# A change to a kernel

A Trainium2 kernel in raw Bass. Each change is traced through the code before it is run; then its result is given, and at the end why.

## The inputs

The reference program's inputs, by name, type and shape:

~~~text
x: float32 [4, 512, 512]
fside_BxS2xS2_0: float32 [4, 512, 512]
ctx_1024: float32 [4, 512, 256]
L0_attn_w_qa: float32 [512, 384]
L0_attn_q_norm_w: float32 [384]
L0_attn_w_qb: float32 [384, 3072]
L0_attn_w_kva: float32 [512, 192]
L0_attn_kv_norm_w: float32 [128]
L0_attn_w_kvb: float32 [128, 4096]
L0_attn_w_o: float32 [2048, 512]
L0_ffn_router_w: float32 [8, 512]
L0_ffn_w1: float32 [8, 512, 128]
L0_ffn_w2: float32 [8, 128, 512]
L0_ffn_w3: float32 [8, 512, 128]
~~~

## The kernel

This version passes the check below. Parts that the changes do not touch are left out, as marked.

~~~python
import concourse.bass as bass
from concourse import mybir
from contextlib import ExitStack
import math
B, L, D = 4, 512, 512
P = 128
TB = L // P
NT = B * TB
DC = D // P
H, DN, DR, DV = 16, 128, 64, 128
QL, KVL = 384, 128
QC = QL // P
AW = QL + KVL + DR
NPAIR = B * H // 2
# ... lines 15 to 20 left out
def decoder_layer(nc, x, fside, ctxw, w_qa, q_norm_w, w_qb, w_kva, kv_norm_w, w_kvb, w_o,
                  router_w, w1, w2, w3, rope_tab, out):
    fp32, fp16, bf16, u32 = mybir.dt.float32, mybir.dt.float16, mybir.dt.bfloat16, mybir.dt.uint32
# ... lines 24 to 26 left out
    def sem(name):
        return es.enter_context(nc.semaphore(name))
    def at(t, off, n):
        return t[:, off:off + n] if isinstance(off, int) else t[:, bass.ds(off, n)]
    x1_dram = nc.dram_tensor("x_after_attention", (B, L, D), fp32, kind="Internal").ap()
    with es:
        ident16 = es.enter_context(nc.sbuf_tensor("ident16", [P, P], fp16))
        identb = es.enter_context(nc.sbuf_tensor("identb", [P, P], bf16))
        identf = es.enter_context(nc.sbuf_tensor("identf", [P, P], fp32))
        maskb = es.enter_context(nc.sbuf_tensor("maskb", [P, P], bf16))
        scal = es.enter_context(nc.sbuf_tensor("scal", [P, 40], fp32))
        banks = [es.enter_context(nc.psum_tensor(f"bank{i}", [P, 512], fp32)) for i in range(8)]
# ... lines 39 to 52 left out
        ARENA = 52400
        arena = es.enter_context(nc.sbuf_tensor("arena", [P, ARENA], fp32))
        place = [0]
        def take(cols, dt=fp32):
            words = cols if dt in (fp32, u32) else (cols + 1) // 2
            a = arena[:, place[0]:place[0] + words]
            place[0] += words
            assert place[0] <= ARENA, place
            return a if dt == fp32 else a.bitcast(dt)
        WA = take(2 * DC * AW, fp16)
        WQ = take(2 * QC * H * DN, fp16)
# ... lines 64 to 81 stand in the diff
        take(CT_N + CN_N + KR_N, fp16)
# ... lines 83 to 89 stand in the diff
        CF = take(QL + KVL)
        CH = take(2 * (QL + KVL), fp16)
        KF = take(2 * DR)
        KN = take(3 * P, fp16)
# ... lines 94 to 101 left out
        square_out = take(QL + KVL, fp16)
        SO = arena[:, early_free:early_free + H * D]
        place[0] = fixed
        SB = take(QC * H * (DN + DR))
        SK = take(H * (DN + DV))
        HB = take(2 * 2 * QC * DN, fp16)
        HK = take(2 * 2 * 2 * P, fp16)
        assert place[0] <= XA_AT
        place[0] = XA_AT + TB * D
        SA = take(DC * AW)
        HO = take(2 * 2 * D, fp16)
        HBT = take(2 * 2 * QC * P, fp16)
        HKT = take(2 * 2 * 2 * P, fp16)
        assert place[0] <= prepared
        const_made = sem("const_made")
        tab_in = sem("tab_in")
        wa_in, wb_in, wk_in, wo_in, nw_in = (sem(n) for n in ("wa_in", "wb_in", "wk_in", "wo_in", "nw_in"))
        normed = sem("normed")
        amax_done, amax_all, units = sem("amax_done"), sem("amax_all"), sem("units")
        wa_hi, wa_lo = sem("wa_hi"), sem("wa_lo")
        hw_hi, hw_lo = sem("hw_hi"), sem("hw_lo")
        ho_hi, ho_lo = sem("ho_hi"), sem("ho_lo")
        hw_t, hw_teb, hw_tek = sem("hw_t"), sem("hw_teb"), sem("hw_tek")
        hw_q, hw_o = sem("hw_q"), sem("hw_o")
        hw_qh, hw_ql, hw_oh, hw_ol = sem("hw_qh"), sem("hw_ql"), sem("hw_oh"), sem("hw_ol")
        dve_set = sem("dve_set")
        xt_in, ln_stat, ln_agg, ln_var, ln_rstd, xn_made, xn_hi, xn_lo = (
            sem(n) for n in ("xt_in", "ln_stat", "ln_agg", "ln_var", "ln_rstd", "xn_made", "xn_hi", "xn_lo"))
        xn_t, xn_te, qa_mm, kv_mm, sq_done, sv_made, srq_made = (
            sem(n) for n in ("xn_t", "xn_te", "qa_mm", "kv_mm", "sq_done", "sv_made", "srq_made"))
        cf_made, ch_hi, ch_lo, kr_own, kr_made, cn_made, ct_t, kr_t, ct_te, kr_te = (
            sem(n) for n in ("cf_made", "ch_hi", "ch_lo", "kr_own", "kr_made", "cn_made", "ct_t", "kr_t", "ct_te", "kr_te"))
        srq_pow = sem("srq_pow")
        s_mm, s_max, s_bias, s_exp, s_rc, s_hi, s_lo = (
            sem(n) for n in ("s_mm", "s_max", "s_bias", "s_exp", "s_rc", "s_hi", "s_lo"))
# ... lines 137 to 144 stand in the diff
        bank16 = [b_[:, :].bitcast(fp16) for b_ in banks]
        bankb = [b_[:, :].bitcast(bf16) for b_ in banks]
        def place_of(par):
            if isinstance(par, int):
                return ODD_AT if par else EVEN_AT
            return ((par + 1) & 1) * (EVEN_AT - ODD_AT) + ODD_AT
        def rows_of(par, first, n, rows, tile):
            v = at(arena16, place_of(par) + first, n).rearrange("p (a q) -> p a q", a=rows)
            return v[:, :, tile * P:(tile + 1) * P] if isinstance(tile, int) else v[:, :, bass.ds(tile * P, P)]
        def part_ct(par, tile):
            return rows_of(par, 0, CT_N, 2 * (QC + 1), tile)
        def part_cn(par, tile):
            return rows_of(par, CT_N, CN_N, 2, tile)
        def part_kr(par, tile):
            return rows_of(par, CT_N + CN_N, KR_N, 3, tile)
        def ct(par, hl, chunk, tok, n):
            return at(arena16, place_of(par) + ((hl * 4 + chunk) * L + tok), n)
        def cn(par, hl, tile):
            return at(arena16, place_of(par) + (CT_N + (hl * TB + tile) * P), P)
        def kr(par, kind, tok, n):
            return at(arena16, place_of(par) + (CT_N + CN_N + kind * L + tok), n)
        def wq(hl, chunk, head):
            return at(WQ, (hl * QC + chunk) * H * DN + head * DN, DN)
        def wr(hl, chunk, pair):
            return at(WR, (hl * QC + chunk) * H * DR + pair * 2 * DR, 2 * DR)
        def wo(hl, head):
            return at(WO, head * (2 * D) + hl * D, D)
        def ot(gpar, hl, head, tok, n):
            return at(OT, gpar * (2 * GH * L) + head * L + (hl * GH) * L + tok, n)
        def qn(h, hl, tok, n):
            return QN[:, (h * 2 + hl) * L + tok:(h * 2 + hl) * L + tok + n]
        def qr(par, kind, tok, n):
            return QR[:, (par * 3 + kind) * L + tok:(par * 3 + kind) * L + tok + n]
        def pt(hp, hl, kt, q, n):
            o = ((hp * TB + kt) * 2 + hl) * L + q
# ... lines 180 to 184 left out
            return PF[:, k * (k + 1) // 2 * P:(k + 1) * (k + 2) // 2 * P]
        def ph(k):
# ... lines 187 to 208 stand in the diff
        def started(q):
            return not (isinstance(q, int) and q < 0)
        XALL_AT = XA_AT - (B - 1) * TB * D
        XALL = arena[:, XALL_AT:XALL_AT + NT * D]
        place[0] = 0
# ... lines 214 to 216 left out
        assert place[0] <= early_free
        W3S = take(E * D)
        W1B, W3B, W2B = (take(E * D, bf16) for _ in range(3))
        moe = place[0]
# ... lines 221 to 223 left out
        assert place[0] <= XALL_AT
        place[0] = XALL_AT + NT * D
# ... lines 226 to 229 left out
        QXT = [take(DC * L, bf16) for _ in range(2)]
        QWT = [take(DC * L, bf16) for _ in range(2)]
# ... lines 232 to 244 left out
        place[0] = moe
# ... lines 246 to 255 left out
        (wf_in, wc_in, w1_in, w3_in, w2_in, rw_in, w_cast) = (
            sem(n) for n in ("wf_in", "wc_in", "w1_in", "w3_in", "w2_in", "rw_in", "w_cast"))
        x_in = [sem(f"x_in{b}") for b in range(B - 1)]
        late_const = sem("late_const")
        q_stat, q_agg, q_var, q_rstd, q_norm = (sem(n) for n in ("q_stat", "q_agg", "q_var", "q_rstd", "q_norm"))
        c_t, c_max, c_own, c_pow, c_diag, c_bc = (sem(n) for n in ("c_t", "c_max", "c_own", "c_pow", "c_diag", "c_bc"))
        x_q, x_t, x_te, w_q, w_t, w_te = (sem(n) for n in ("x_q", "x_t", "x_te", "w_q", "w_t", "w_te"))
        qx_r, qw_r, v_diag, v_bc, v_own, l_mm, l_out = (
            sem(n) for n in ("qx_r", "qw_r", "v_diag", "v_bc", "v_own", "l_mm", "l_out"))
        w_row, s_row, w_scaled, qx_c, qw_c, x_own, w_own = (
            sem(n) for n in ("w_row", "s_row", "w_scaled", "qx_c", "qw_c", "x_own", "w_own"))
        act_s, act_m, wsb_made, x2_made = sem("act_s"), sem("act_m"), sem("wsb_made"), sem("x2_made")
        rt_t, rt_made = sem("rt_t"), sem("rt_made")
        m_stat, m_agg, m_var, m_rstd, m_norm, m_t, m_t32, m_tb = (
            sem(n) for n in ("m_stat", "m_agg", "m_var", "m_rstd", "m_norm", "m_t", "m_t32", "m_tb"))
        m_sc, m_own, m_dz, m_ez, m_w = (sem(n) for n in ("m_sc", "m_own", "m_dz", "m_ez", "m_w"))
        m_x, m_silu, m_h, m_ht, m_hte, m_y, m_out, y_out = (
            sem(n) for n in ("m_x", "m_silu", "m_h", "m_ht", "m_hte", "m_y", "m_out", "y_out"))
# ... lines 274 to 280 left out
        def load_weights(sp, u, l, b, after=None):
# ... lines 282 to 287 left out
        def first_weights(sp):
            sp.wait_ge(qn_mm, 2 * NPAIR)
# ... lines 290 to 292 left out
        def later_sync(sp):
# ... lines 294 to 296 left out
            sp.wait_ge(y_added, NPAIR)
# ... lines 298 to 312 left out
            sp.wait_ge(y_out, 16 * NT)
        def later_pool(pool):
            pool.wait_ge(y_added, NPAIR)
# ... lines 316 to 328 left out
            with pool.Fori(0, B // 2) as r:
# ... lines 330 to 347 left out
                pool.tensor_tensor(X, X, HF[0], ALU.add).then_inc(x2_made, 1)
# ... lines 349 to 367 left out
        def later_act(act):
            act.preload_act_table_set("silu_and_others")
            act.wait_ge(y_added, NPAIR)
            act.wait_ge(w1_in, DC * 16)
            act.activation(W1B, W1S, ACT.Copy).then_inc(w_cast, 1)
            act.wait_ge(w3_in, DC * 16)
            act.activation(W3B, W3S, ACT.Copy).then_inc(w_cast, 1)
# ... lines 375 to 385 left out
            def transposed(r, l, u, kind):
# ... lines 387 to 389 left out
                for t in range(TB):
                    act.wait_ge(tr, li * TB + t + 1)
                    act.activation(dst[u].rearrange("p (c q) -> p c q", c=DC)[:, 0:c, t * P:(t + 1) * P],
                                   bankb[4 * u + t % 2][:, 0:wid].rearrange("p (c q) -> p c q", c=c),
                                   ACT.Copy).then_inc(te, 1)
            def output_scales(r, l, u):
                act.wait_ge(w_row, layer_of(r, l, u) + 1)
                act.activation(WSB[u], banks[4 * u + 2][:, :], ACT.Copy).then_inc(wsb_made, 1)
# ... lines 398 to 402 left out
            with act.Fori(0, B // 2) as r:
                for l in range(2):
                    for u in range(2):
                        wid, li = LIN[l][0], layer_of(r, l, u)
                        act.wait_ge(v_bc, li * 2 + 2)
                        act.activation(WSB[u][:, 0:wid], banks[4 * u + 3][:, 0:wid], ACT.Copy).then_inc(s_row, 1)
# ... lines 409 to 423 left out
            act.activation(W2B, W1S, ACT.Copy).then_inc(w_cast, 1)
            def front(n):
                act.wait_ge(m_t, n + 1)
                act.activation(XTB, banks[0][:, :], ACT.Copy).then_inc(m_tb, 1)
                act.activation(XT32, banks[0][:, :], ACT.Copy).then_inc(m_t32, 1)
# ... lines 429 to 433 left out
            def evac(n):
                act.wait_ge(m_ht, n + 1)
                act.activation(MHT, bankb[6], ACT.Copy).then_inc(m_hte, 1)
# ... lines 437 to 446 left out
        def later_dve(dve):
# ... lines 448 to 501 left out
            def quantise(r, l, u, kind):
# ... lines 503 to 519 left out
                for t in range(TB):
                    dve.tensor_scalar(d3[:, t, 0:wid], d3[:, t, 0:wid], iv[:, t:t + 1], ROUND,
                                      ALU.mult, ALU.add).then_inc(made, 1)
# ... lines 523 to 533 left out
            def outputs(r, l, u):
# ... lines 535 to 542 left out
                if l == 1 and u == 1:
                    dve.wait_ge(l_out, li * TB + TB)
                    X = at(XALL, batch_of(r, u) * TB * D, TB * D)
                    dve.tensor_tensor(X, X, HF[u], ALU.add).then_inc(x2_made, 1)
# ... lines 547 to 570 left out
            def stats(n):
# ... lines 572 to 576 left out
                dve.tensor_scalar(meps, mmv[:, 1:2], 1e-5, None, ALU.add).then_inc(m_var, 1)
            def apply(n):
# ... lines 579 to 581 left out
                dve.tensor_scalar(MXT, xall(n), mmv[:, 0:1], mrs, ALU.subtract, ALU.mult).then_inc(m_norm, 1)
# ... lines 583 to 585 left out
            def route(n):
# ... lines 587 to 591 left out
                dve.tensor_tensor(DZ, MX[:, 1:2], MX[:, 0:1], ALU.subtract).then_inc(m_dz, 1)
# ... lines 593 to 601 left out
                dve.tensor_tensor(WV, WV, WV2, ALU.add).then_inc(m_w, 1)
# ... lines 603 to 614 left out
            def add_out(n):
                dve.wait_ge(m_y, n + 1)
                dve.tensor_tensor(xall(n), banks[7][:, :], xall(n), ALU.add).then_inc(m_out, 1)
# ... lines 618 to 638 left out
        def later_pe(pe):
# ... lines 640 to 755 left out
            with pe.Fori(1, NT - 1) as n:
# ... lines 757 to 761 left out
            up(NT - 1)
            down(NT - 2)
            hidden_t(NT - 1)
            down(NT - 1)
        block = es.enter_context(nc.Block())
        @block.sync
        def _(sp):
            def load_xa(b):
                src = x[b] if isinstance(b, int) else x[bass.ds(b, 1)].rearrange("a l n -> (a l) n")
# ... lines 771 to 775 left out
                         w_kva.rearrange("(c p) n -> p c n", p=P)).then_inc(wa_in, 16)
            load_xa(0)
# ... lines 778 to 784 stand in the diff
                         w_o.rearrange("(h p) n -> p h n", p=P)).then_inc(wo_in, 16)
            def load_xt(n):
                if not (isinstance(n, int) and n == TB):
                    sp.wait_ge(xn_made, n)
                xf = x.rearrange("b l n -> (b l) n")
                src = xf[n * P:(n + 1) * P, :] if isinstance(n, int) else xf[bass.ds(n * P, P), :]
                sp.dma_start(XT, src).then_inc(xt_in, 16)
            def store_xa(b):
                sp.wait_ge(y_added, 8 * b + 8)
                dst = x1_dram[b] if isinstance(b, int) else x1_dram[bass.ds(b, 1)].rearrange("a l n -> (a l) n")
# ... lines 795 to 799 left out
            def turn_probs(i, g):
                Hd, k = 2 * i + (g >> 2), g & 3
                sp.wait_ge(s_lo, 8 * i + g + 1)
# ... lines 803 to 822 stand in the diff
                        if g == 3:
                            store_xa(i // 8 - 1)
                        if g == 7:
                            reload_xa(i // 8)
                    if i == NPAIR - 1 and g == 3:
# ... lines 828 to 830 left out
        def _(pool):
# ... lines 832 to 834 left out
            for t, fill in ((ident16, 1.0), (identb, 1.0), (identf, 1.0)):
# ... lines 836 to 839 left out
            for t in (ident16, identb, identf):
# ... lines 841 to 849 left out
                pool.tensor_tensor(srq, sv, half[:, 0:2], ALU.pow).then_inc(srq_pow, 1)
            def bias(G, g):
                pool.wait_ge(s_max, G + 1)
# ... lines 853 to 874 stand in the diff
                        if g == 3:
                            prep_norm(prep[0])
# ... lines 877 to 879 left out
            for n in range(TB):
                if n + 1 < TB:
                    prep_rstd(n + 1)
# ... lines 883 to 891 stand in the diff
            act.preload_act_table_set("exp_and_others")
            def split_head(h, hp):
                if not (isinstance(h, int) and h < 2):
                    act.wait_ge(hw_t, 2 * h - 2)
                B3 = SB.rearrange("p (c h n) -> p c h n", c=QC, h=H)
                src = B3[:, :, h:h + 1, :] if isinstance(h, int) else B3[:, :, bass.ds(h, 1), :]
                src = src.rearrange("p c a n -> p c (a n)")
                act.activation(HB[:, hp * 768:hp * 768 + 384].rearrange("p (c n) -> p c n", c=QC),
                               src[:, :, 0:DN], ACT.Copy, scale=ainv[:, 3:4])
                R3 = WR[:, 0:QC * H * DR].rearrange("p (c n) -> p c n", c=QC)
                dst = R3[:, :, h * DR:(h + 1) * DR] if isinstance(h, int) else R3[:, :, bass.ds(h * DR, DR)]
                act.activation(dst, src[:, :, DN:DN + DR], ACT.Copy, scale=ainv[:, 3:4])
                for kv in range(2):
                    last = act.activation(HK[:, hp * 512 + kv * 256:hp * 512 + kv * 256 + P],
                                          at(SK, h * 256 + kv * P, P), ACT.Copy, scale=ainv[:, 1 + kv:2 + kv])
                last.then_inc(hw_hi, 1)
            def split_out(h, hp):
                if not (isinstance(h, int) and h < 2):
                    act.wait_ge(hw_o, h - 1)
                act.activation(HO[:, hp * 1024:hp * 1024 + D], at(SO, h * D, D), ACT.Copy,
                               scale=ainv[:, 4:5]).then_inc(ho_hi, 1)
            def transposed(h, hp):
                act.wait_ge(hw_t, 2 * h + 2)
                act.activation(HKT[:, hp * 512:(hp + 1) * 512], bank16[1 + 4 * hp][:, 0:512], ACT.Copy).then_inc(hw_tek, 1)
            def head_products(h, hp):
                act.wait_ge(hw_q, h + 1)
                q3 = WQ[:, 0:QC * H * DN].rearrange("p (c n) -> p c n", c=QC)
                act.activation(q3[:, :, bass.ds(h * DN, DN)], banks[2 + 4 * hp][:, 0:384].rearrange("p (c n) -> p c n", c=QC),
                               ACT.Copy).then_inc(hw_qh, 1)
                act.wait_ge(hw_o, h + 1)
                act.activation(wo(0, h), banks[3 + 4 * hp][:, :], ACT.Copy).then_inc(hw_oh, 1)
# ... lines 923 to 939 left out
            def prep_hi(n):
# ... lines 941 to 943 left out
                act.activation(XH[:, 0:D], XN, ACT.Copy).then_inc(xn_hi, 1)
            def prep_te(n, bank=P_BANK):
                act.wait_ge(xn_t, n + 1)
                act.activation(XNT, bank16[bank][:, :], ACT.Copy).then_inc(xn_te, 1)
# ... lines 948 to 953 left out
            def prep_scale(n):
                act.wait_ge(srq_made, n + 1)
                if not (isinstance(n, int) and n == 0):
                    act.wait_ge(ch_lo, n)
                act.activation(CF[:, 0:QL], banks[P_BANK][:, 0:QL], ACT.Copy, scale=srq[:, 0:1])
                act.activation(CF[:, QL:QL + KVL], banks[Y_BANK][:, 0:KVL], ACT.Copy,
                               scale=srq[:, 1:2]).then_inc(cf_made, 1)
            def prep_cn(n, par, tile):
                act.wait_ge(ch_lo, n + 1)
                act.activation(part_cn(par, tile), CH.rearrange("p (l c) -> p l c", l=2)[:, :, QL:QL + KVL],
                               ACT.Copy).then_inc(cn_made, 1)
            def exps(G, g):
# ... lines 966 to 968 left out
                if not (isinstance(G, int) and G < 4):
# ... lines 970 to 972 left out
            def out_hi(Hd, gpar, slot):
                act.wait_ge(pv_mm, Hd + 1)
                act.activation(ot(gpar, 0, slot, 0, L), banks[O_BANK][:, :], ACT.Copy).then_inc(o_hi, 1)
# ... lines 976 to 988 stand in the diff
                    if g == 5 and not first:
                        Hd = 2 * i - 1
                        out_hi(Hd, (Hd >> 3) & 1, Hd & 7)
                    if g == 0 and not first:
                        Hd = 2 * i - 2
                        out_hi(Hd, (Hd >> 3) & 1, Hd & 7)
                    if g == 2:
                        qn_hi_(2 * i + 1, 1)
                    if g == 6 and not last:
                        qn_hi_(2 * i + 2, 0)
                    exps(G + g, g)
                    if prep is not None and (j, g) == (0, 4):
                        prep_scale(prep[0])
                    if prep is not None and j == 0:
                        if g == 0:
                            prep_hi(prep[0])
                        if g == 1:
                            prep_te(prep[0])
                        if g == 3:
# ... lines 1008 to 1019 stand in the diff
                prep_squares(n)
# ... lines 1021 to 1024 left out
                if n < QC:
                    act.wait_ge(wb_in, 16)
                    act.wait_ge(nw_in, 32)
# ... lines 1028 to 1036 stand in the diff
        @block.vector
        def _(dve):
# ... lines 1039 to 1043 left out
            def units_of_latents():
# ... lines 1045 to 1055 left out
                dve.scalar_tensor_tensor(out=WA[:, DC * AW:2 * DC * AW], in0=SA, scalar=ainv[:, 0:1],
                                         in1=WA[:, 0:DC * AW], op0=ALU.mult, op1=ALU.subtract).then_inc(wa_lo, 1)
# ... lines 1058 to 1082 left out
            def split_out(h, hp):
                dve.wait_ge(ho_hi, h + 1)
                o = hp * 1024
                dve.scalar_tensor_tensor(out=HO[:, o + D:o + 2 * D], in0=at(SO, h * D, D), scalar=ainv[:, 4:5],
                                         in1=HO[:, o:o + D], op0=ALU.mult, op1=ALU.subtract).then_inc(ho_lo, 1)
# ... lines 1088 to 1090 left out
            def head_products(h, hp):
# ... lines 1092 to 1094 left out
                dve.tensor_tensor(q3l[:, :, bass.ds(h * DN, DN)], banks[2 + 4 * hp][:, 0:384].rearrange("p (c n) -> p c n", c=QC),
                                  q3[:, :, bass.ds(h * DN, DN)], ALU.subtract).then_inc(hw_ql, 1)
                dve.wait_ge(hw_oh, h + 1)
                dve.tensor_tensor(wo(1, h), banks[3 + 4 * hp][:, :], wo(0, h), ALU.subtract).then_inc(hw_ol, 1)
# ... lines 1099 to 1115 left out
            def prep_ln(n):
                if isinstance(n, int) and n < TB:
# ... lines 1118 to 1127 left out
                dve.tensor_scalar(veps, mv[:, 1:2], 1e-5, None, ALU.add).then_inc(ln_var, 1)
            def prep_xn(n):
                dve.wait_ge(ln_rstd, n + 1)
                src = XA[:, n * D:(n + 1) * D] if isinstance(n, int) and n < TB else XT
                dve.tensor_scalar(XN, src, mv[:, 0:1], rstd, ALU.subtract, ALU.mult).then_inc(xn_made, 1)
            def prep_lo(n):
                dve.wait_ge(xn_hi, n + 1)
                dve.tensor_tensor(XH[:, D:2 * D], XN, XH[:, 0:D], ALU.subtract).then_inc(xn_lo, 1)
            def prep_var(n):
                dve.wait_ge(sq_done, n + 1)
                dve.tensor_scalar(sv[:, 0:1], ssq[:, 0:1], ua2[:, 0:1], 1e-6, ALU.mult, ALU.add)
                dve.tensor_scalar(sv[:, 1:2], ssq[:, 1:2], ua2[:, 1:2], 1e-6, ALU.mult, ALU.add).then_inc(sv_made, 1)
            def prep_srq(n):
                dve.wait_ge(srq_pow, n + 1)
                dve.tensor_scalar(srq, srq, amx[:, 0:1], None, ALU.mult).then_inc(srq_made, 1)
# ... lines 1143 to 1151 stand in the diff
                dve.tensor_tensor(KF[:, DR:DR + 32], ps[:, KVL + 32:KVL + 64], sin0, ALU.mult)
                dve.tensor_tensor(KF[:, DR + 32:DR + 64], ps[:, KVL:KVL + 32], sin1, ALU.mult).then_inc(kr_own, 1)
            def prep_rope_sum(n):
                dve.wait_ge(kr_own, 4 * n + 1)
                dve.tensor_tensor(KF[:, 0:DR], KF[:, 0:DR], KF[:, DR:2 * DR], ALU.add).then_inc(kr_own, 1)
# ... lines 1157 to 1163 left out
                dve.tensor_tensor(KN[:, DR:P], KF[:, DR:2 * DR], KN[:, 0:DR], ALU.subtract).then_inc(kr_made, 1)
            def prep_split(n):
                dve.wait_ge(cf_made, n + 1)
                if not (isinstance(n, int) and n == 0):
# ... lines 1168 to 1171 left out
                dve.tensor_tensor(CH[:, 512:1024], CF, CH[:, 0:512], ALU.subtract).then_inc(ch_lo, 1)
            def prep_out(n, par, tile, bank=P_BANK):
                dve.wait_ge(ct_t, n + 1)
                dve.tensor_copy(part_ct(par, tile), bank16[bank].rearrange("p (a q) -> p a q", a=8))\
                    .then_inc(ct_te, 1)
                dve.wait_ge(kr_t, n + 1)
                dve.tensor_copy(part_kr(par, tile), bank16[R_BANK][:, 0:3 * P].rearrange("p (a q) -> p a q", a=3))\
                    .then_inc(kr_te, 1)
            def row_max(G, g):
                n = ((g & 3) + 1) * P
                dve.wait_ge(s_mm, G + 1)
# ... lines 1183 to 1190 left out
            def probs_hi(i, g):
                k, G = g & 3, 8 * i + g
                dve.wait_ge(s_r4, G + 1)
                if not (isinstance(i, int) and i == 0 and g < 4):
# ... lines 1195 to 1197 left out
            def probs_lo(G, g):
                k = g & 3
                dve.wait_ge(s_hi, G + 1)
                dve.scalar_tensor_tensor(out=ph_part(k, 1), in0=pf(k).rearrange("p (t c) -> p t c", c=P),
                                         scalar=R4[:, k:k + 1], in1=ph_part(k, 0), op0=ALU.mult,
                                         op1=ALU.subtract).then_inc(s_lo, 1)
            def out_lo(Hd, gpar, slot):
                dve.wait_ge(o_hi, Hd + 1)
                dve.tensor_tensor(ot(gpar, 1, slot, 0, L), banks[O_BANK][:, :], ot(gpar, 0, slot, 0, L),
                                  ALU.subtract).then_inc(o_lo, 1)
            def qn_lo_(Hd, h):
                dve.wait_ge(qn_hi, Hd + 1)
                dve.tensor_tensor(qn(h, 1, 0, L), banks[Q_BANK][:, :], qn(h, 0, 0, L), ALU.subtract).then_inc(qn_lo, 1)
            def rotate(i):
# ... lines 1212 to 1227 stand in the diff
                xa = at(XA, (q & 3) * D, D)
                dve.scalar_tensor_tensor(out=xa, in0=banks[Y_BANK][:, :], scalar=sc_y, in1=xa, op0=ALU.mult,
                                         op1=ALU.add).then_inc(y_added, 1)
            def pair(i, j, first=False, last=False, prep=None):
                G = 8 * i
                for g in range(8):
                    row_max(G + g, g)
                    if g > 0:
                        row_scale(G + g - 1, g - 1)
                    elif not first:
                        row_scale(G - 1, 7)
                    if g == 2:
                        qn_lo_(2 * i + 1, 1)
                    if g == 4 and not last:
                        rotate(i + 1)
                    if g == 5 and not first:
                        Hd = 2 * i - 1
                        out_lo(Hd, (Hd >> 3) & 1, Hd & 7)
                    if g == 6 and not last:
                        qn_lo_(2 * i + 2, 0)
                    if prep is not None and j == 0:
                        if g == 0:
                            prep_ln(prep[0])
                        if g == 1:
                            prep_lo(prep[0])
                    if g > 0:
                        probs_hi(i, g - 1)
                        probs_lo(G + g - 1, g - 1)
                    elif not first:
                        probs_hi(i - 1, 7)
                        probs_lo(G - 1, 7)
                    if prep is not None and j == 0:
                        if g == 0:
                            prep_xn(prep[0])
                        if g == 3:
                            prep_var(prep[0])
                            prep_rope(prep[0], prep[2])
                            prep_srq(prep[0])
                            prep_rope_sum(prep[0])
                        if g == 5:
                            prep_split(prep[0])
                    if g == 0 and not first:
                        Hd = 2 * i - 2
                        out_lo(Hd, (Hd >> 3) & 1, Hd & 7)
                    if prep is not None and j == 1 and g == 1:
                        prep_out(*prep)
                    if (j, g) in ADD and started(i - ADD[j, g]):
                        add_y(i - ADD[j, g])
# ... lines 1276 to 1285 left out
            k3 = SK.rearrange("p (h n) -> p h n", h=H)
            dve.tensor_reduce(amax[:, 1:2], k3[:, :, 0:DN], AX.XY, ALU.max, apply_absolute_value=True)
# ... lines 1288 to 1294 stand in the diff
                    prep_xn(n + 1)
                    prep_lo(n + 1)
# ... lines 1297 to 1305 left out
            own(last)
            dve.tensor_reduce(amax[:, 3:4], amaxq, AX.X, ALU.max)
# ... lines 1308 to 1316 stand in the diff
            out_lo(2 * NPAIR - 2, 1, GH - 2)
            out_lo(2 * NPAIR - 1, 1, GH - 1)
            for q in range(NPAIR - 5, NPAIR):
# ... lines 1320 to 1322 left out
        def _(pe):
            pe.wait_ge(const_made, 12)
            def transpose_head(h, hp):
                pe.wait_ge(hw_lo, h + 1)
                if not (isinstance(h, int) and h < 2):
# ... lines 1328 to 1337 left out
            def multiply_head(h, hp):
                pe.wait_ge(hw_teb, h + 1)
                pe.wait_ge(hw_tek, h + 1)
                if not (isinstance(h, int) and h < 2):
# ... lines 1342 to 1344 left out
                for r in range(QC):
# ... lines 1346 to 1354 left out
            def all_heads():
# ... lines 1356 to 1359 left out
                with pe.Fori(1, H // 2 - 1) as hh:
# ... lines 1361 to 1363 left out
                with pe.Fori(H // 2 - 1, H // 2) as hh:
# ... lines 1365 to 1372 left out
            def prep_mm(n):
                pe.wait_ge(xn_te, n + 1)
                for lo, wid, bank, done in ((0, QL, P_BANK, qa_mm), (QL, KVL + DR, Y_BANK, kv_mm)):
                    k = 0
                    for c in range(DC):
                        for a, b in TRI:
# ... lines 1379 to 1383 left out
            def prep_t2(n, i=None, bank=P_BANK):
                pe.wait_ge(ch_lo, n + 1)
                for a in range(8):
                    last = pe.transpose(bank16[bank][:, a * P:(a + 1) * P], CH[:, a * P:(a + 1) * P], ident16[:, :])
# ... lines 1388 to 1393 stand in the diff
                                        ident16[:, :])
                last.then_inc(kr_t, 1)
            def rope_mm(i, prep=None):
                if prep is not None:
# ... lines 1398 to 1413 stand in the diff
                    pe.wait_ge(qn_lo, Hd)
                k = 0
                for c in range(QC):
                    for a, b in TRI:
                        last = pe.matmul(banks[Q_BANK][:, :], wq(a, c, (i & 7) * 2 + h), ct(bp, b, c, 0, L),
                                         start=(k == 0), stop=(k == 3 * QC - 1))
                        k += 1
                last.then_inc(qn_mm, 1)
            def scores(i, j, g):
                h, k, bp = g >> 2, g & 3, (i >> 3) & 1
                n, bank = (k + 1) * P, banks[S_BANKS[g % 3]]
# ... lines 1425 to 1431 stand in the diff
                q = k * P
                pe.matmul(bank[:, 0:n], qn(h, 0, q, P), ct(bp, 0, QC, 0, n), start=True, stop=False)
                pe.matmul(bank[:, 0:n], qn(h, 0, q, P), ct(bp, 1, QC, 0, n), start=False, stop=False)
                pe.matmul(bank[:, 0:n], qn(h, 1, q, P), ct(bp, 0, QC, 0, n), start=False, stop=False)
                pe.matmul(bank[:, 0:n], qr(j, h, q, P), kr(bp, 0, 0, n), start=False, stop=False)
                pe.matmul(bank[:, 0:n], qr(j, 2, q, P), kr(bp, 1 + h, 0, n), start=False, stop=False)
                pe.matmul(bank[:, q:n], identb[:, :], maskb[:, :], start=False, stop=True).then_inc(s_mm, 1)
            def values(i, h):
                Hd, bp = 2 * i + h, (i >> 3) & 1
# ... lines 1441 to 1443 left out
                if not (isinstance(i, int) and i == 0 and h == 0):
                    pe.wait_ge(o_lo, Hd)
                for kt in range(TB):
                    for n, (a, b) in enumerate(TRI):
                        last = pe.matmul(banks[O_BANK][:, kt * P:L], cn(bp, a, kt), pt(h, b, kt, kt * P, L - kt * P),
                                         start=(kt == 0 and n == 0), stop=(kt == TB - 1 and n == 2))
                last.then_inc(pv_mm, 1)
            def project(q, heads, prep=None):
                gp = (q >> 2) & 1
                if heads[0] == 0:
                    pe.wait_ge(o_lo, 8 * (q >> 2) + 8)
                    if not (isinstance(q, int) and q == 0):
# ... lines 1456 to 1458 left out
                for k in heads:
                    for n, (a, b) in enumerate(TRI):
# ... lines 1461 to 1464 left out
            def pair(i, j, first=False, last=False, prep=None):
                for g in range(8):
                    scores(i, j, g)
                    if prep is not None and j == 1 and g == 0:
                        prep_t2(prep[0], i)
                    if prep is not None and j == 0:
                        if g == 2:
                            if started(i - 5):
                                pe.wait_ge(y_added, i - 4)
                            prep_mm(prep[0])
                    if g == 1:
                        nope_mm(i, 1)
                        if prep is not None and j == 0:
                            prep_t(prep[0])
                    if g == 4 and not first:
                        values(i - 1, 1)
                    if not last:
                        if g == 3:
                            rope_mm(i + 1, prep if j == 1 else None)
                        if g == 5:
                            nope_mm(i + 1, 0)
                    if g == 7:
                        values(i, 0)
                    if (j, g) in PROJECT:
                        back, heads = PROJECT[j, g]
                        if started(i - back):
                            project(i - back, heads, prep if j == 0 else None)
# ... lines 1492 to 1497 stand in the diff
                if n:
                    pe.wait_ge(ct_te, n)
                    pe.wait_ge(kr_te, n)
# ... lines 1501 to 1513 stand in the diff
                project(q, range(GH))
            later_pe(pe)
def rope_table():
# ... lines 1517 to 1522 left out
    ang = np.outer(np.arange(L, dtype=np.float32), inv).astype(np.float32)
    scale = 0.1 * math.log(factor) + 1.0
    c, s = np.cos(ang) * scale, np.sin(ang) * scale
# ... lines 1526 to 1546 left out
~~~

## The check

Each version is built for the chip and then run in the instruction-level simulator with its race detector on. The run must end, and the outputs must be finite and agree with the reference within bounds. A version can fail by a data race, a semaphore race, a deadlock, NaN or inf, wrong values, a read of memory that it has not written, or a refusal by the build. The simulator fills memory that was never written with NaN and refuses most reads of bytes that still belong to an earlier tile.

## Change 1, to the kernel above

~~~diff
--- before.py
+++ after.py
@@ -64,18 +64,19 @@
         WR = take(2 * QC * H * DR, fp16)
         early_free = place[0]
         WO = take(2 * H * D, fp16)
-        ROPE = take(2 * TB * 2 * DR)
+        ROPE = take(2 * TB * DR)
+        COST, SINT = take(L), take(L)
         fixed = place[0]
         OT = take(2 * 2 * GH * L, fp16)
         CT_N, CN_N, KR_N = 2 * (QC + 1) * L, 2 * TB * KVL, 3 * L
         ODD_AT = 2 * place[0]
         take(CT_N + CN_N + KR_N, fp16)
-        RT1, RT2 = take(TB * 2 * DR), take(TB * 2 * DR)
+        RT1 = take(L)
         PF = take(10 * P)
         PH = take(20 * P, fp16)
         XA_AT = place[0]
         XA = take(TB * D)
-        RHL = take(3 * L, fp16)
+        RSW = take(L)
         PT = take(2 * 2 * TB * L, fp16)
         prepared = place[0]
         EVEN_AT = 2 * place[0]
@@ -83,7 +84,9 @@
         arena16 = arena[:, :].bitcast(fp16)
         XT = take(D)
         QN = take(2 * 2 * L, fp16)
+        QR_AT = place[0]
         QR = take(2 * 3 * L, fp16)
+        ROPEF = arena[:, QR_AT:QR_AT + 2 * TB * 2 * DR]
         XN = take(D)
         XH = take(2 * D, fp16)
         XNT = take(2 * D, fp16)
@@ -137,8 +140,9 @@
         pt_in = [sem(f"pt_in{k}") for k in range(TB)]
         s_r4 = sem("s_r4")
         pv_mm, o_hi, o_lo, qn_mm, qn_hi, qn_lo = (sem(n) for n in ("pv_mm", "o_hi", "o_lo", "qn_mm", "qn_hi", "qn_lo"))
-        r_mm, r_rot, r_sum, r_hi, r_split, r_in = (
-            sem(n) for n in ("r_mm", "r_rot", "r_sum", "r_hi", "r_split", "r_in"))
+        r_mm, r_swap, r_rot, r_sin, r_sum, r_hi, r_split = (
+            sem(n) for n in ("r_mm", "r_swap", "r_rot", "r_sin", "r_sum", "r_hi", "r_split"))
+        tab_t, tab_made = sem("tab_t"), sem("tab_made")
         y_mm, y_added, xa_in, xa_out = sem("y_mm"), sem("y_added"), sem("xa_in"), sem("xa_out")
         TRI = ((0, 0), (0, 1), (1, 0))
         S_BANKS, T_BANK, O_BANK, Y_BANK, Q_BANK, R_BANK, P_BANK = (0, 1, 2), 2, 3, 4, 5, 6, 7
@@ -187,22 +191,11 @@
             return PH[:, k * (k + 1) * P:(k + 1) * (k + 2) * P]
         def ph_part(k, hl):
             return ph(k).rearrange("p (t l c) -> p t l c", l=2, c=P)[:, :, hl, :]
-        def walk(eng, pair):
-            def prep_of(d):
-                n = d + TB
-                return n, (n >> 2) & 1, n & 3
-            for d in range(3):
-                for j in range(2):
-                    pair(2 * d + j, j, first=(d + j == 0), prep=prep_of(d))
-            with eng.Fori(3, 12) as d:
-                prep = prep_of(d)
-                for j in range(2):
-                    pair(d * 2 + j, j, prep=prep)
-            with eng.Fori(12, 15) as d:
-                for j in range(2):
-                    pair(d * 2 + j, j)
-            for j in range(2):
-                pair(30 + j, j, last=(j == 1))
+        def walk(pair):
+            for i in range(NPAIR):
+                n = i // 2 + TB
+                pair(i, i & 1, first=(i == 0), last=(i == NPAIR - 1),
+                     prep=(n, (n >> 2) & 1, n & 3) if n < NT else None)
         PROJECT = {(0, 6): (4, range(0, 4)), (1, 0): (5, range(4, 6)), (1, 2): (5, range(6, 8)),
                    (1, 5): (4, range(0, 1)), (1, 6): (4, range(1, 5)), (0, 0): (5, range(5, 8))}
         ADD = {(1, 3): 5, (0, 1): 5}
@@ -778,7 +771,9 @@
             sp.dma_start(qnw, q_norm_w.rearrange("(c p) -> p c", p=P), allow_slow_non_contiguous=True).then_inc(nw_in, 16)
             sp.dma_start(knw, kv_norm_w.rearrange("(c p) -> p c", p=P), allow_slow_non_contiguous=True).then_inc(nw_in, 16)
             sp.dma_start(SK, w_kvb).then_inc(wk_in, 16)
-            sp.dma_start(ROPE, rope_tab).then_inc(tab_in, 16)
+            sp.dma_start(ROPE.rearrange("p (a d) -> p a d", d=DR),
+                         rope_tab.rearrange("p (a h d) -> p a h d", h=2, d=DR)[:, :, 0, :]).then_inc(tab_in, 16)
+            sp.dma_start(ROPEF, rope_tab).then_inc(tab_in, 16)
             sp.dma_start(SB.rearrange("p (c n) -> p c n", c=QC),
                          w_qb.rearrange("(c p) n -> p c n", p=P)).then_inc(wb_in, 16)
             sp.dma_start(SO.rearrange("p (h n) -> p h n", h=H),
@@ -803,20 +798,10 @@
                 if k == 0 and Hd >= 2:
                     sp.wait_ge(pv_mm, Hd - 1)
                 sp.dma_start_transpose(pt_blocks(g >> 2, k), ph(k)).then_inc(pt_in[k], 16)
-            def turn_queries(i):
-                sp.wait_ge(r_split, i + 1)
-                if i >= 2:
-                    sp.wait_ge(s_mm, 8 * i - 8)
-                par = i & 1
-                sp.dma_start_transpose(QR[:, par * 1536:(par + 1) * 1536].rearrange("p (t q) -> p t q", t=12),
-                                       RHL).then_inc(r_in, 16)
             load_xt(TB)
-            turn_queries(0)
             for i in range(NPAIR):
                 for g in range(8):
                     turn_probs(i, g)
-                    if g == 4 and i + 1 < NPAIR:
-                        turn_queries(i + 1)
                     if g == 3 and i % 2 == 0 and i // 2 + 5 < NT:
                         load_xt(i // 2 + 5)
                     if i % 8 == 4 and i >= 12:
@@ -853,22 +838,26 @@
                 k = g & 3
                 pool.tensor_tensor(NB[:, k:k + 1], NEGM[:, k:k + 1], sc_exp, ALU.mult).then_inc(s_bias, 1)
             def rope_sum(i):
+                pool.wait_ge(r_swap, i + 1)
+                pool.tensor_tensor(RSW, RSW, SINT, ALU.mult).then_inc(r_sin, 1)
                 pool.wait_ge(r_rot, i + 1)
-                pool.tensor_tensor(RT1, RT1, RT2, ALU.add).then_inc(r_sum, 1)
-            def rope_split(i):
+                pool.wait_ge(r_sin, i + 1)
+                pool.tensor_tensor(RT1, RT1, RSW, ALU.add).then_inc(r_sum, 1)
+            def rope_split(i, par):
                 pool.wait_ge(r_hi, i + 1)
-                low = RHL[:, 2 * L:3 * L].rearrange("p (t h d) -> p h t d", h=2, d=DR)
-                whole = RT1.rearrange("p (h t d) -> p h t d", h=2, d=DR)
-                high = RHL[:, 0:2 * L].rearrange("p (h t k d) -> p h t k d", h=2, t=TB, k=2)
-                pool.tensor_tensor(low, whole, high[:, :, :, 0, :], ALU.subtract).then_inc(r_split, 1)
+                for h in range(2):
+                    a, o = h * DR, (par * 3 + h) * L
+                    last = pool.tensor_tensor(QR[a:a + DR, (par * 3 + 2) * L:(par * 3 + 3) * L], RT1[a:a + DR, :],
+                                              QR[a:a + DR, o:o + L], ALU.subtract)
+                last.then_inc(r_split, 1)
             def pair(i, j, first=False, last=False, prep=None):
                 for g in range(8):
                     bias(8 * i + g, g)
                     if not last:
                         if g == 4:
                             rope_sum(i + 1)
-                        if g == 5:
-                            rope_split(i + 1)
+                        if g == 6:
+                            rope_split(i + 1, 1 - j)
                     if prep is not None and j == 0:
                         if g == 0:
                             prep_rstd(prep[0])
@@ -883,9 +872,10 @@
                 prep_norm(n)
             pool.wait_ge(amax_done, 2)
             pool.partition_all_reduce(amx[:, 3:5], amax[:, 3:5], P, RMAX).then_inc(amax_all, 1)
+            pool.wait_ge(tab_made, 2)
             rope_sum(0)
-            rope_split(0)
-            walk(pool, pair)
+            rope_split(0, 0)
+            walk(pair)
             later_pool(pool)
         @block.scalar
         def _(act):
@@ -976,13 +966,21 @@
             def qn_hi_(Hd, h):
                 act.wait_ge(qn_mm, Hd + 1)
                 act.activation(qn(h, 0, 0, L), banks[Q_BANK][:, :], ACT.Copy).then_inc(qn_hi, 1)
-            def rope_hi(i):
+            def rope_swap(i):
+                act.wait_ge(r_mm, i + 1)
+                if i > 0:
+                    act.wait_ge(r_sum, i)
+                for a in range(0, P, 64):
+                    for o in (0, 32):
+                        last = act.activation(RSW[a + o:a + o + 32, :], banks[R_BANK][a + 32 - o:a + 64 - o, :], ACT.Copy)
+                last.then_inc(r_swap, 1)
+            def rope_hi(i, par):
                 act.wait_ge(r_sum, i + 1)
-                if not (isinstance(i, int) and i == 0):
-                    act.wait_ge(r_in, 16 * i)
-                v = RHL[:, 0:2 * L].rearrange("p (a k d) -> p a k d", k=2, d=DR)
-                act.activation(v[:, :, 1, :], RT1.rearrange("p (a d) -> p a d", d=DR), ACT.Copy)
-                act.activation(v[:, :, 0, :], RT1.rearrange("p (a d) -> p a d", d=DR), ACT.Copy).then_inc(r_hi, 1)
+                for h in range(2):
+                    o = (par * 3 + h) * L
+                    for a in range(0, P, DR):
+                        last = act.activation(QR[a:a + DR, o:o + L], RT1[h * DR:(h + 1) * DR, :], ACT.Copy)
+                last.then_inc(r_hi, 1)
             def pair(i, j, first=False, last=False, prep=None):
                 G = 8 * i
                 for g in range(8):
@@ -1008,12 +1006,17 @@
                             prep_squares(prep[0])
                         if g == 7:
                             prep_cn(*prep)
-                    if g == 4 and not last:
-                        rope_hi(i + 1)
+                    if g == 3 and not last:
+                        rope_swap(i + 1)
+                    if g == 5 and not last:
+                        rope_hi(i + 1, 1 - j)
             prep_hi(0)
             act.wait_ge(units, 1)
             act.activation(WA[:, 0:DC * AW], SA, ACT.Copy, scale=ainv[:, 0:1]).then_inc(wa_hi, 1)
             prep_te(0, T_BANK)
+            act.wait_ge(tab_t, 1)
+            act.activation(COST, banks[0][:, :], ACT.Copy).then_inc(tab_made, 1)
+            act.activation(SINT, banks[1][:, :], ACT.Copy).then_inc(tab_made, 1)
             for n in range(TB):
                 if n + 1 < TB:
                     prep_hi(n + 1)
@@ -1028,9 +1031,10 @@
                     w = SB[:, n * 3072:(n + 1) * 3072]
                     act.activation(w, w, ACT.Copy, scale=qnw[:, n:n + 1]).then_inc(normed, 1)
             all_heads()
-            rope_hi(0)
+            rope_swap(0)
+            rope_hi(0, 0)
             qn_hi_(0, 0)
-            walk(act, pair)
+            walk(pair)
             out_hi(2 * NPAIR - 2, 1, GH - 2)
             out_hi(2 * NPAIR - 1, 1, GH - 1)
             later_act(act)
@@ -1143,9 +1147,9 @@
             def prep_rope(n, tile):
                 ps = banks[Y_BANK]
                 dve.wait_ge(sq_done, n + 1)
-                cos = at(ROPE, tile * 2 * DR, DR)
-                sin0 = at(ROPE, (TB + tile) * 2 * DR, DR // 2)
-                sin1 = at(ROPE, (TB + tile) * 2 * DR + DR // 2, DR // 2)
+                cos = at(ROPE, tile * DR, DR)
+                sin0 = at(ROPE, (TB + tile) * DR, DR // 2)
+                sin1 = at(ROPE, (TB + tile) * DR + DR // 2, DR // 2)
                 if not (isinstance(n, int) and n == 0):
                     dve.wait_ge(kr_t, n)
                 dve.tensor_tensor(KF[:, 0:DR], ps[:, KVL:KVL + DR], cos, ALU.mult)
@@ -1212,16 +1216,7 @@
                 dve.wait_ge(r_mm, i + 1)
                 if not (isinstance(i, int) and i == 0):
                     dve.wait_ge(r_split, i)
-                q, (c, s) = banks[R_BANK][:, :], (ROPE[:, 0:512], ROPE[:, 512:1024])
-                by_tile, by_head = "p (t h d) -> p t h d", "p (h t d) -> p t h d"
-                dve.tensor_tensor(RT1.rearrange(by_head, h=2, d=DR), q.rearrange(by_tile, h=2, d=DR),
-                                  c.rearrange(by_tile, h=2, d=DR), ALU.mult)
-                by_tile, by_head = "p (t h k d) -> p t h k d", "p (h t k d) -> p t h k d"
-                q4, s4 = (a.rearrange(by_tile, h=2, k=2, d=DR // 2) for a in (q, s))
-                t4 = RT2.rearrange(by_head, h=2, k=2, d=DR // 2)
-                dve.tensor_tensor(t4[:, :, :, 0, :], q4[:, :, :, 1, :], s4[:, :, :, 0, :], ALU.mult)
-                dve.tensor_tensor(t4[:, :, :, 1, :], q4[:, :, :, 0, :], s4[:, :, :, 1, :], ALU.mult)\
-                    .then_inc(r_rot, 1)
+                dve.tensor_tensor(RT1, banks[R_BANK][:, :], COST, ALU.mult).then_inc(r_rot, 1)
             def add_y(q):
                 dve.wait_ge(y_mm, q + 1)
                 dve.wait_ge(xa_in, 16 * (q >> 3) + 16)
@@ -1288,7 +1283,7 @@
             dve.tensor_reduce(amax[:, 2:3], k3[:, :, DN:DN + DV], AX.XY, ALU.max, apply_absolute_value=True)\
                 .then_inc(amax_done, 1)
             units_of_latents()
-            dve.wait_ge(tab_in, 16)
+            dve.wait_ge(tab_in, 32)
             for n in range(TB):
                 if n + 1 < TB:
                     prep_ln(n + 1)
@@ -1308,9 +1303,10 @@
             dve.wait_ge(wo_in, 16)
             largest(amax[:, 4:5], SO).then_inc(amax_done, 1)
             all_heads()
+            dve.wait_ge(tab_made, 2)
             rotate(0)
             qn_lo_(0, 0)
-            walk(dve, pair)
+            walk(pair)
             row_scale(8 * NPAIR - 1, 7)
             probs_hi(NPAIR - 1, 7)
             probs_lo(8 * NPAIR - 1, 7)
@@ -1388,6 +1384,7 @@
                 last.then_inc(ct_t, 1)
                 pe.wait_ge(kr_made, n + 1)
                 if i is not None:
+                    pe.wait_ge(r_swap, i + 1)
                     pe.wait_ge(r_rot, i + 1)
                 for a in range(3):
                     last = pe.transpose(bank16[R_BANK][:, a * P:(a + 1) * P], KN[:, a * P:(a + 1) * P],
@@ -1398,16 +1395,22 @@
                     pe.wait_ge(kr_te, prep[0] + 1)
                 bp = (i >> 3) & 1
                 pe.wait_ge(ct_te, 4 * (i >> 3) + 4)
-                if not (isinstance(i, int) and i == 0):
+                if i > 0:
+                    pe.wait_ge(r_swap, i)
                     pe.wait_ge(r_rot, i)
-                for t in range(TB):
-                    k = 0
-                    for c in range(QC):
-                        for a, b in TRI:
-                            last = pe.matmul(banks[R_BANK][:, t * P:(t + 1) * P], ct(bp, a, c, t * P, P),
-                                             wr(b, c, i & 7), start=(k == 0), stop=(k == 3 * QC - 1))
-                            k += 1
+                k = 0
+                for c in range(QC):
+                    for a, b in TRI:
+                        last = pe.matmul(banks[R_BANK][:, :], wr(b, c, i & 7), ct(bp, a, c, 0, L),
+                                         start=(k == 0), stop=(k == 3 * QC - 1))
+                        k += 1
                 last.then_inc(r_mm, 1)
+            def rope_tables():
+                pe.wait_ge(tab_in, 32)
+                for n in range(2 * TB):
+                    last = pe.transpose(banks[n // TB][:, n % TB * P:(n % TB + 1) * P], ROPEF[:, n * P:(n + 1) * P],
+                                        identf[:, :])
+                last.then_inc(tab_t, 1)
             def nope_mm(i, h):
                 bp, Hd = (i >> 3) & 1, 2 * i + h
                 if not (isinstance(i, int) and i == 0 and h == 0):
@@ -1425,7 +1428,8 @@
                 if k == 0:
                     pe.wait_ge(qn_lo, 2 * i + h + 1)
                 if g == 0:
-                    pe.wait_ge(r_in, 16 * i + 16)
+                    pe.wait_ge(r_hi, i + 1)
+                    pe.wait_ge(r_split, i + 1)
                     pe.wait_ge(kr_te, 4 * (i >> 3) + 4)
                 if not (isinstance(i, int) and i == 0 and g < 3):
                     pe.wait_ge(s_exp, 8 * i + (g - 2 if g >= 3 else (-1, 0, -2)[g]))
@@ -1492,6 +1496,7 @@
             prep_t(0, T_BANK)
             pe.wait_ge(wa_lo, 1)
             prep_mm(0)
+            rope_tables()
             for n in range(TB):
                 if n + 1 < TB:
                     prep_t(n + 1, T_BANK)
@@ -1501,13 +1506,14 @@
                 prep_t2(n, None, O_BANK)
                 if n + 1 < TB:
                     prep_mm(n + 1)
+            pe.wait_ge(tab_made, 2)
             all_heads()
             pe.wait_ge(hw_ql, H)
             pe.wait_ge(hw_ol, H)
             pe.wait_ge(kr_te, TB)
             rope_mm(0)
             nope_mm(0, 0)
-            walk(pe, pair)
+            walk(pair)
             values(NPAIR - 1, 1)
             project(NPAIR - 5, range(5, GH))
             for q in range(NPAIR - 4, NPAIR):
~~~

### Trace

1. The diff, in order:
- Space: ROPE shrinks to 512 words; COST and SINT (512 each) are new. RT1 becomes [128,512], RT2 goes, and RSW replaces RHL. ROPEF overlays QR.
- Semaphores: r_in goes; r_swap, r_sin, tab_t and tab_made come.
- `walk` is unrolled over 32 pairs.
- Sync: two DMAs raise tab_in; `turn_queries` goes.
- Pool: `rope_sum` multiplies RSW by SINT, then adds; `rope_split` writes QR.
- ACT: `rope_swap` reads R_BANK; `rope_hi` writes QR; COST and SINT are copied from banks 0 and 1.
- DVE: `rotate` becomes one multiply out of R_BANK; the ROPE indices are halved; the tab_in wait is 32.
- PE: `rope_mm` produces transposed queries; `rope_tables` is new; waits change.

2. Space. Up to `fixed` the change is -512+1024 = +512 words, and RT1/RT2 give back 512, so XA_AT is unmoved. The staging overlay takes SB 9216 + SK 4096 + HB 768 + HK 512 = 14592 words. From `fixed` to XA_AT there are OT 8192 + parts 3328 + RT1 512 + PF 1280 + PH 1280 = 14592, so `assert place[0] <= XA_AT` holds with equality. The second overlay is SA 2304 + HO 1024 + HBT 768 + HKT 512 = 4608, against RSW 512 + PT 4096 = 4608, again equal. The later total falls by 256 words. Both asserts hold.

3. Overlays in time. RT1 lies at `fixed`+11520, inside SK (9216 to 13312). Its first writer, `rotate(0)`, waits `r_mm`, and PE reaches `rope_mm(0)` only after `pe.wait_ge(hw_ql, H)` and `hw_ol, H`, when the SK heads are finished. RSW lies on SA; `rope_swap(0)` waits the same r_mm, long after wa_lo. ROPEF takes 1024 of QR's 1536 words; PE reads it before `tab_t`, ACT waits tab_t before it ever writes QR, and Pool waits `tab_made, 2`. These close.

4. Table values. rope_tab viewed as (a h d) has eight 128-column blocks. Transposes n = 0..3 fill bank 0 and n = 4..7 fill bank 1, fp32 in and fp32 out, with identf ready by `const_made, 12`. COST and SINT therefore have rows (h,d) and columns token. ROPE keeps h = 0 only, and `prep_rope` indexes `tile * DR` and `(TB + tile) * DR`, which matches. Both consumers of the DMAs wait for 32, the full sum of two 16s. `all_heads` on PE comes after `tab_made, 2`, so banks 0 and 1 are not reused early.

5. Query values. `rope_mm` gives wr.T @ ct = [128 (h,d), 512]. `rope_swap` for a = 0: o = 0 puts rows 32..63 into rows 0..31, and o = 32 puts rows 0..31 into 32..63; a = 64 likewise. Times SINT, this is the same pairing as sin0 and sin1 in `prep_rope`. `rope_hi` puts head h's 64 rows into both halves of kind h; `rope_split` puts the residue into kind 2 at rows h*64. `scores` uses `qr(j, h)` with kr kind 0 (hi, lo) and `qr(j, 2)` with kind 1+h. The values agree. Start partitions are 0, 32, 64 and 96, and Pool's operands all lie in SBUF.

6. Unrolling. n = i//2+4 < 16 gives a prep for i = 0..23, as d < 12 did. `started(i - 5)` is false through i = 4 and true from 5. Integer arguments satisfy the `isinstance` branches; at n ≥ 4 `prep_xn` selects XT. Nothing differs here.

7. Does the chain deadlock? In pair i at g = 3, ACT waits r_mm i+2. PE issues `rope_mm(i+1)` after `scores(3)`, which needs s_exp 8i+1, already given by ACT's second trip. `rope_mm(i+1)` needs r_swap and r_rot i+1, both from the earlier pair. DVE rotates at g = 4 after row_max(4), Pool sums after bias 4, ACT's `rope_hi` follows exps(5), and Pool splits after bias 6. Each wait looks back to an earlier instruction. No cycle appears.

8. SBUF ordering. Pool's RSW product waits r_swap and its sum waits r_rot and r_sin. The next `rope_swap` waits `r_sum, i`; the next `rotate` waits `r_split, i`, which itself followed r_hi. QR of one parity is rewritten at pair i g = 5, when exps(i,5) has followed s_mm, and so all scores of i-1. Closed.

9. Who reads R_BANK, and is that ordered? ACT: `act.wait_ge(r_mm, i + 1)`, then four activations out of `banks[R_BANK]` over rows 0..127, `then_inc(r_swap, 1)`. DVE: `dve.wait_ge(r_mm, i + 1)`, `dve.wait_ge(r_split, i)`, then `dve.tensor_tensor(RT1, banks[R_BANK][:, :], COST, ALU.mult)`. Does DVE wait r_swap? Only Pool and PE do. Does ACT wait r_rot before swapping? No; its other wait is `r_sum, i`, which concerns pair i-1.

10. First trip: after all_heads ACT stands at `rope_swap(0)` and DVE at `rotate(0)`, whose `tab_made, 2` is long met. Both are released by r_mm = 1 and both read all four quadrants of bank 6 together. A middle trip, i = 10: ACT swaps after exps(83), DVE rotates after row_max(84); row_max(84) needs s_mm 85, issued by PE after rope_mm, and ACT's four copies follow the same r_mm. Nothing orders the two reads. The last, i = 31, is the same. In the old code DVE alone read this bank for the queries.

11. Is read against read harmless? The Trainium skill's PSUM page says every pairing of two engines on one bank and quadrant at once is a PSUM_COLLISION, ScalarE read with VectorE read included, with wrong data returned. The kernel otherwise orders such pairs: `out_lo` waits `o_hi`, `qn_lo_` waits `qn_hi`, and `prep_rope` reads Y_BANK only after `sq_done`, with srq_made letting ACT back in afterwards.

12. PE writes to the bank stay safe: `rope_mm` and `prep_t2` wait both r_swap and r_rot.

13. Weighing: space, values, progress and SBUF order hold. The two unordered reads of bank 6 by ACT and DVE stand open from the first rotation on. The forecast is a data race of the PSUM bank kind; what remains uncertain is whether the detector counts two reads.

Verdict before the run: it fails with a data race (chance of passing: 24 in 100).

### Result

The version failed with a data race.

~~~text
PsumBankConflict: PSUM bank conflict (core 0): Activation READ(bank6) and the earlier DVE READ(bank6) both use PSUM bank 6, partitions 32-63, and nothing orders them: the earlier instruction is DVE instruction #238 and engine Activation is only synchronized with DVE instructions through #237.
Prior Instruction I-4301 : DVE TensorTensor wait:S[r_mm]>=1 out=[dt.float32@arena_set+32768:[[52400, 128], [1, 512]]] in=[dt.float32@bank6_set:[[512, 128], [1, 512]], dt.float32@arena_set+20224:[[52400, 128], [1, 512]]] op=AluOpType.mult  update:S[r_rot]++1
Current Instruction I-2020 : ACT Activation wait:S[r_mm]>=1 out=[dt.float32@arena_set+37888:[[52400, 32], [1, 512]]] in=[dt.float32@bank6_set+16384:[[512, 32], [1, 512]], 0, 1, 0] func=ActivationFunctionType.Copy 
Prior Instruction Traceback:
  File
~~~

## Trying a fix

Steps 9 and 10 found it. DVE's I-4301 is `rotate(0)`; ACT's I-2020 is the first copy of `rope_swap(0)`, reading bank 6 at partition 32 (16384 / 512). Both wait only for `r_mm` >= 1. DVE must wait for `r_swap` instead.

~~~diff
--- before.py
+++ after.py
@@ -1214,5 +1214,5 @@
                 dve.tensor_tensor(qn(h, 1, 0, L), banks[Q_BANK][:, :], qn(h, 0, 0, L), ALU.subtract).then_inc(qn_lo, 1)
             def rotate(i):
-                dve.wait_ge(r_mm, i + 1)
+                dve.wait_ge(r_swap, i + 1)
                 if not (isinstance(i, int) and i == 0):
                     dve.wait_ge(r_split, i)
~~~

`r_swap` follows all four ACT copies, and those follow `r_mm`, so DVE's read now comes after both ACT's reads and PE's writes in every pair. ACT swaps at g = 3 and waits only for `r_mm` and the earlier `r_sum`, never for this `rotate`, so no cycle arises. Counts and space stay unchanged. The remaining risk is a later fault that the stop at the first rotation hid; steps 4 to 8 found none. Chance of passing: 87 in 100.

The patched version failed with a data race.

~~~text
RaceCondition: Serialization hazard (Pool instruction with Q7 core 4 reading SBUF partitions 64-79 then Pool instruction with Q7 core 0 reading SBUF partitions 64-79): the earlier instruction is Pool instruction #46 and engine Pool is only synchronized with Pool instructions through #45 when the current instruction issues; two Q7 cores both reading, or both writing, the same 16 SBUF partitions at the same time can corrupt data and hang the Pool engine (seen on trn2 hardware). Make the Pool engine wait for the earlier instruction's completion before it issues the current one.
Earlier instruction:
I-803 :  PL TensorTensor wait:S[s_max]>=7 out=[dt.float32@arena_set+51810:[[52400, 128], [1, 1]]] in=[dt.float32@arena_set+51806:[[52400, 128], [1, 1]], dt.float32@scal_set+24:[[40, 128], [1, 1]]] op=AluOpType.mult  update:S[s_bias]++1
Current instruction:
[cut]
~~~

### A second try, on top of the first

The bank 6 conflict is gone; a fault that it hid now shows. I-803, with `s_max` >= 7, is `bias(6, 6)` of pair 0: it starts at partition 0, so its core 4 reads 64-79. The current instruction is cut, but core 0 on 64-79 means start partition 64, which fits the h = 1 half of change 1's `rope_split(1, 1)`, issued next after the h = 0 half. Its `r_hi` wait orders the earlier `rope_sum`, not this bias. The next `bias` has the mirror hazard, since `s_max` 8 does not depend on `r_split`. Two waits could mend these, but one subtraction starting at partition 0 removes both. It needs each head's high part on its own 64 rows at one column offset, so ACT also copies RT1 into kind 2 and Pool subtracts in place there.

~~~diff
--- before.py
+++ after.py
@@ -846,9 +846,6 @@
             def rope_split(i, par):
                 pool.wait_ge(r_hi, i + 1)
-                for h in range(2):
-                    a, o = h * DR, (par * 3 + h) * L
-                    last = pool.tensor_tensor(QR[a:a + DR, (par * 3 + 2) * L:(par * 3 + 3) * L], RT1[a:a + DR, :],
-                                              QR[a:a + DR, o:o + L], ALU.subtract)
-                last.then_inc(r_split, 1)
+                low = QR[:, (par * 3 + 2) * L:(par * 3 + 3) * L]
+                pool.tensor_tensor(low, RT1, low, ALU.subtract).then_inc(r_split, 1)
             def pair(i, j, first=False, last=False, prep=None):
                 for g in range(8):
@@ -977,4 +974,5 @@
             def rope_hi(i, par):
                 act.wait_ge(r_sum, i + 1)
+                act.activation(QR[:, (par * 3 + 2) * L:(par * 3 + 3) * L], RT1, ACT.Copy)
                 for h in range(2):
                     o = (par * 3 + h) * L
~~~

Every printed Pool compute instruction then starts at partition 0, so each core keeps its own partitions. The residue is unchanged: kind 2 holds the same fp16 rounding of RT1. `r_hi` follows the new copy, and ACT's overwrite of kind 2 follows `exps(i, 5)`, hence the scores of pair i-1 and their `r_split`. Counts and space stay. The new risks are the in-place fp16 subtraction and a further fault in later pairs. Chance of passing: 84 in 100.

The patched version passed the check.

The pass bears out both tries in the simulator; the patched version was not run on a chip. The two tries together cure both faults: the first orders DVE's read after ACT's, and the second gives each 16 partitions to the same Q7 core in `rope_split` as in the Pool instructions beside it. That the second fault's current instruction is the h = 1 half of `rope_split(1, 1)` is inferred, since the message is cut. That `exps(i, 5)` follows the scores of pair i-1 rests on its waits, which are left out. The patch gives up the overlap of swap and multiply on one rotation and adds an ACT copy. "DVE must wait" is too strong: ACT could wait for `r_rot` instead. "`s_max` 8 does not depend on `r_split`" is false: `scores` waits for `r_split` 1; it is 2, `rope_split(1, 1)`'s, that is not waited for.

## Why change 1 failed

Before the change DVE was the only reader of the query product in this bank.

The Trainium skill's PSUM page gives the rule: a ScalarE read with a VectorE read of one bank and quadrant at the same time raises `PSUM_COLLISION`, and the colliding reads mostly return wrong data. By that page, a chip would report the error and could compute wrong values wherever the two reads overlap; this version was not run on one.

The second fault has its own rule: the Q7 cores of a Pool compute instruction are counted from the operand's start partition. Two Pool instructions with different starts can put two cores on the same 16 partitions, and where both cores read them, or both write them, they need an order between them. The old `rope_split` started at partition 0.

The trace in hindsight. The forecast was right. Steps 9 and 10 decided it, and the message confirms them at the first rotation.

Step 7 has a false detail, "already given by ACT's second trip". `scores` at g = 3 needs s_exp 8i+1, and `exps(G + g, g)` at g = 0 makes that, assuming one increment a call. This is the first trip; the increment line is left out.

Step 10's "The last, i = 31, is the same" holds only for the rotation's number. In the pair numbering used just before it, pair 31 is `last` and does no rotation; pair 30 issues the last one.

Step 5 lists the start partitions and asks of Pool only whether its operands lie in SBUF, and steps 8 and 13 close the SBUF order. The first try's run points to what they missed: `rope_split` starts at partition 64 for its second head, beside Pool instructions that start at 0.

The result settles step 13's doubt: the detector counts two reads. The failing run stopped at the first rotation. The patched version ran to the end with agreeing outputs, which bears out the progress and value findings for that version, with its changed wait and subtraction.

To carry over. When a change gives a second engine a read of a PSUM bank and quadrant, check that something orders the ScalarE and VectorE reads there, directly or through another engine. A shared wait on the matmul's semaphore orders each after the write but not the two reads against each other.
